# A change to a kernel

A Trainium2 kernel in raw Bass. Each change is traced through the code before it is run; then its result is given, and at the end why.

## The inputs

From the reference program:

~~~python
kernel_name = 'mk_gnn_preln_d2_gnn_r8_f8fe67'
~~~

The reference program's inputs, by name, type and shape:

~~~text
x: float32 [6250, 256]
src: int32 [100000]
dst: int32 [100000]
edge_type_2: int32 [100000]
L0_gnn_mask_embed: float32 [256]
L0_gnn_Wl: float32 [3, 256, 256]
L0_gnn_Wr: float32 [3, 256, 256]
L0_gnn_b: float32 [3, 256]
L0_gnn_gamma: float32 [3, 256]
L0_gnn_beta: float32 [3, 256]
L0_gnn_rmean: float32 [3, 256]
L0_gnn_rvar: float32 [3, 256]
L1_gnn_W_rel: float32 [2, 256, 256]
L1_gnn_b_rel: float32 [2, 256]
L1_gnn_W_ih: float32 [1024, 256]
L1_gnn_b_ih: float32 [1024]
L1_gnn_b_hh: float32 [1024]
L1_gnn_W1: float32 [128, 256]
L1_gnn_b1: float32 [128]
L1_gnn_W2: float32 [128, 128]
L1_gnn_b2: float32 [128]
L1_gnn_W3: float32 [256, 128]
L1_gnn_b3: float32 [256]
~~~

## The kernel

This version passes the check below. Parts that the changes do not touch are left out, as marked.

~~~python
from contextlib import ExitStack
import concourse.bass as bass
from concourse import mybir
F32 = mybir.dt.float32
I32 = mybir.dt.int32
ALU = mybir.AluOpType
ACT = mybir.ActivationFunctionType
N, E, D = 6250, 100000, 256
P = 128
KD = D // P
TN = 125
TILES = N // TN
EP, EC = 125, E // 125
GROUP = 16
HALF = GROUP // 2
CHUNKS = -(-(E // P + TILES) // GROUP) * GROUP
GROUPS = CHUNKS // GROUP
BLOCKS = -(-CHUNKS // P)
CP = BLOCKS * P
LEAD = GROUPS - TILES
W = D + 1
CROW = CP // 2
STAGED = 2 * (GROUPS + 1)
PS = 4
LAYERS = 3
EPS = 1e-5
SRC_BITS = 13
DST_SHIFT, REL_SHIFT = SRC_BITS, 2 * SRC_BITS
BIG = float(1 << 20)
XB = 5
STEPS = TILES // XB
COUNTS = 7
COUNTS_V = 21
assert TN * TILES == N and EP * EC == E and CHUNKS * P >= E + TILES * P and LEAD >= 1
PE_AT = [(4, 6), (2, 4), (2, 4, 12, 13, 15), (2, 4, 12, 13, 14)]
DVE_AT = [(0, 1, 2, 8), (0, 7), (0, 1, 5, 6, 7, 9, 10), (0, 9, 10, 15)]
HOT_AT = (3, 12)
def gnn(nc, x, src, dst, rel, mask_embed, Wl, Wr, b, gamma, beta, rmean, rvar,
        WrelT, b_rel, WihT, b_ih, b_hh, W1T, b1, W2T, b2, W3T, b3, out):
    ctx = ExitStack()
    with ctx:
        ctx.enter_context(nc.allow_non_contiguous_dma(reason="bias columns and row ends: a few elements"))
        def sb(name, shape, dt=F32):
            return ctx.enter_context(nc.sbuf_tensor(name, shape, dt))
        def sem(name):
            return ctx.enter_context(nc.semaphore(name))
        rec_dram = nc.dram_tensor("rec_dram", (E + P,), I32, kind="Internal").ap()
        slot_dram = nc.dram_tensor("slot_dram", (CP * P,), I32, kind="Internal").ap()
        H = [nc.dram_tensor(f"h{i}_dram", (N, D), F32, kind="Internal").ap() for i in range(LAYERS)]
        X1 = nc.dram_tensor("x1_dram", (N, D), F32, kind="Internal").ap()
        MSG = nc.dram_tensor("msg_dram", (2 * N, D), F32, kind="Internal").ap()
        ident = sb("ident", [P, P])
        ones = sb("ones", [P, P])
        tri = sb("tri", [P, P])
        node_iota = sb("node_iota", [P, TN])
        slot_iota = sb("slot_iota", [P, P])
# ... lines 57 to 61 left out
        eps_col = sb("eps_col", [P, 1])
        wl = sb("wl", [P, LAYERS, KD, D])
        wr = sb("wr", [P, LAYERS, KD, D])
        bn = sb("bn", [P, 2, LAYERS * D])
        bnrow = sb("bnrow", [1, 3, LAYERS * D])
# ... lines 67 to 70 left out
        bihc = sb("bihc", [P, 2, 8])
# ... lines 72 to 76 left out
        idx0 = sb("idx0", [P, CP], I32)
        idx1 = sb("idx1", [P, CP], I32)
        dloc = sb("dloc", [P, CP])
# ... lines 80 to 83 left out
        rows = sb("rows", [P, GROUP, W])
# ... lines 85 to 107 left out
        bad = sb("bad", [EP, 3])
# ... lines 109 to 113 left out
        info = sb("info", [P, BLOCKS, 3])
# ... lines 115 to 118 left out
        lnm = sb("lnm", [TN, TILES, 3])
# ... lines 120 to 125 left out
        xs = acc[0:TN, 0:TILES * D].rearrange("p (t d) -> p t d", d=D)
        rows_flat = rows[:, :, :].rearrange("p g w -> p (g w)")
        u_f = rows_flat[:, 0:3 * CP].rearrange("p (k c) -> p k c", k=3)
        u_rel = rows_flat[:, 3 * CP:4 * CP].bitcast(I32)
# ... lines 130 to 137 left out
        u_src = hot_i[:, 0:CP]
        u_dst = hot_i[:, CP:2 * CP]
# ... lines 140 to 159 left out
        N_WTS = len(weights)
        N_CONST = 15
        def bank(name):
            return ctx.enter_context(nc.psum_tensor(name, [P, 512], F32))
        ps = [bank(f"ps{i}") for i in range(PS)]
        pA, pB, pC, pD = bank("pA"), bank("pB"), bank("pC"), bank("pD")
        s_const = sem("s_const")
        s_wts = sem("s_wts")
# ... lines 168 to 170 left out
        s_rec_out = sem("s_rec_out")
        s_dv = sem("s_dv")
        s_pe = sem("s_pe")
# ... lines 174 to 185 left out
        s_unp = sem("s_unp")
        s_turn = sem("s_turn")
        s_x = [sem(f"s_x{q}") for q in range(STEPS)]
        s_lnstat = sem("s_lnstat")
        s_lnsq = sem("s_lnsq")
        s_lnr = sem("s_lnr")
        s_lnh = sem("s_lnh")
        s_h0 = sem("s_h0")
        s_cnt_v = sem("s_cnt_v")
        s_cnt_a = sem("s_cnt_a")
        s_counted = sem("s_counted")
        s_mask = sem("s_mask")
        s_bn = sem("s_bn")
        s_bnsq = sem("s_bnsq")
        s_table = sem("s_table")
        s_held_v = sem("s_held_v")
        s_held_s = sem("s_held_s")
        s_held_g = sem("s_held_g")
# ... lines 204 to 206 left out
        s_sum = sem("s_sum")
        s_acc0 = sem("s_acc0")
        s_acc = sem("s_acc")
        def dense_sems(n):
            names = ("loaded", "xloaded", "deg", "res", "scaled", "tr", "trc", "z", "new", "stored", "stored2", "msgfree",
                     "var", "sd", "rstd", "norm", "trh", "trhc", "y1", "y1c", "y2", "y2c",
                     "gates", "gatec", "cell", "cellt", "hid", "w1", "w1c", "w2", "w2c")
            return {k: sem(f"s_{n}_{k}") for k in names}
        S = dense_sems("dense")
        block = ctx.enter_context(nc.Block())
        BASE = {L: L * TILES for L in range(LAYERS + 1)}
        def tile_rows(t):
            return bass.ds(t * TN, TN)
        def sp_load(sp, L, t, S):
            if L < LAYERS:
                sp.dma_start(ht[0:TN, :], H[L][tile_rows(t), :]).then_inc(S["loaded"], 16)
            else:
                sp.dma_start(xt[0:TN, :], X1[tile_rows(t), :]).then_inc(S["loaded"], 16)
            if L == LAYERS - 1:
                sp.dma_start(xt[0:TN, :], x[tile_rows(t), :]).then_inc(S["xloaded"], 16)
# ... lines 227 to 245 left out
        def sp_dense(sp, L, S):
            sp_load(sp, L, 0, S)
            if L == LAYERS - 1:
                sp.sem_inc(S["msgfree"], 1)
            with sp.Fori(0, TILES - 1) as t:
                sp_store(sp, L, t, S, True)
            sp_store(sp, L, TILES - 1, S, False)
# ... lines 253 to 256 left out
            def degree():
                v.tensor_scalar(deg[0:TN, :], acc[0:TN, bass.ds(t * W + D, 1)], 1.0, None, ALU.max)\
                    .then_inc(S["deg"], 1)
            def inverse():
                v.wait_ge(S["deg"], t * 2 + 1)
                v.reciprocal(inv, deg[0:TN, :]).then_inc(S["deg"], 1)
            def scale():
                if L == 0:
                    v.wait_ge(S["deg"], t * 2 + 2)
                if L < LAYERS:
                    v.tensor_scalar(aggn[0:TN, :], a, inv, None, ALU.mult).then_inc(S["scaled"], 1)
                else:
                    v.tensor_copy(aggn[0:TN, :], a).then_inc(S["scaled"], 1)
            def old():
                v.wait_ge(S["loaded"], t * 16 + 16 * (n + 1))
                v.wait_ge(S["xloaded"], t * 16 + 16)
                v.tensor_tensor(xt[0:TN, :], ht[0:TN, :], xt[0:TN, :], ALU.add).then_inc(S["res"], 1)
# ... lines 274 to 288 left out
            def stats():
                v.wait_ge(S["new"], t + (n + 1))
                v.bn_stats(stat[0:TN, 0:6], x1t[0:TN, :]).then_inc(S["var"], 1)
            def variance():
                v.wait_ge(S["var"], t * 2 + 1)
                v.sem_inc(s_held_v, 1)
                v.bn_aggr(stat[0:TN, 6:8], stat[0:TN, 0:6]).then_inc(S["var"], 1)
            def rstd():
                v.wait_ge(S["sd"], t + 1)
                v.reciprocal(stat[0:TN, 9:10], stat[0:TN, 8:9]).then_inc(S["rstd"], 1)
            def norm():
                v.wait_ge(S["rstd"], t + 1)
                v.tensor_scalar(hn[0:TN, :], x1t[0:TN, :], stat[0:TN, 6:7], stat[0:TN, 9:10],
                                ALU.subtract, ALU.mult).then_inc(S["norm"], 1)
            def cells():
                v.wait_ge(S["gatec"], t + 1)
                v.tensor_tensor(cell[:, 0, :, :], gate[:, 0:2, :], gate[:, 2:4, :], ALU.mult)\
                    .then_inc(S["cell"], 1)
            def hidden():
                v.wait_ge(S["cellt"], t + 1)
                v.tensor_tensor(cell[:, 0, :, :], gate[:, 4:6, :], cell[:, 1, :, :], ALU.mult)\
                    .then_inc(S["hid"], 1)
# ... lines 311 to 317 left out
        def act_turned(a, L, t, S):
            a.wait_ge(S["tr"], t + (BASE[L] + 1))
            k = 4 if L < LAYERS else 2
            a.copy(tT[:, 0:k, :], pA[:, 0:k * TN].rearrange("p (k n) -> p k n", k=k)).then_inc(S["trc"], 1)
        def act_sd(a, t, S):
            a.wait_ge(S["var"], t * 2 + 2)
            a.activation(stat[0:TN, 8:9], stat[0:TN, 7:8], ACT.Sqrt, bias=eps_col[0:TN, :])\
                .then_inc(S["sd"], 1)
        def act_turned_h(a, t, S):
            a.wait_ge(S["trh"], t + 1)
            a.activation(tT[:, 0:2, :], pA[:, 0:2 * TN].rearrange("p (k n) -> p k n", k=2), ACT.Relu)\
                .then_inc(S["trhc"], 1)
        def act_y1(a, t, S):
            a.wait_ge(S["y1"], t + 1)
            for q in range(4):
                i = a.activation(y1[:, q, :], pC[:, q * TN:(q + 1) * TN], ACT.Relu,
                                 bias=brelc[:, q // 2, q % 2:q % 2 + 1])
            i.then_inc(S["y1c"], 1)
        def act_y2(a, t, S):
            a.wait_ge(S["msgfree"], t + 1)
            a.wait_ge(S["y2"], t + 1)
            a.activation(msg[0:TN, :, :], pD[0:TN, :].rearrange("p (r d) -> p r d", r=2), ACT.Relu)\
                .then_inc(S["y2c"], 1)
        def act_gates(a, t, S):
            a.wait_ge(S["gates"], t + 1)
            for q, (c, f) in enumerate(((0, ACT.Sigmoid), (1, ACT.Sigmoid), (4, ACT.Tanh),
                                        (5, ACT.Tanh), (6, ACT.Sigmoid), (7, ACT.Sigmoid))):
                p = pB[:, q * TN:(q + 1) * TN] if q < 4 else pC[:, (q - 4) * TN:(q - 3) * TN]
                i = a.activation(gate[:, q, :], p, f, bias=bihc[:, 0, c:c + 1])
            i.then_inc(S["gatec"], 1)
            a.wait_ge(S["cell"], t + 1)
            a.activation(cell[:, 1, :, :], cell[:, 0, :, :], ACT.Tanh).then_inc(S["cellt"], 1)
        def act_mlp(a, t, S, k):
            a.wait_ge(S[f"w{k}"], t + 1)
            a.activation(z12[:, k - 1, :], pD[:, (k - 1) * P:(k - 1) * P + TN], ACT.Relu,
                         bias=b12[:, k - 1:k]).then_inc(S[f"w{k}c"], 1)
        def pe_turn(pe, L, t, S):
            n = BASE[L]
            pe.wait_ge(S["scaled"], t + (n + 1))
            if L < LAYERS:
                pe.wait_ge(S["loaded"], t * 16 + 16 * (n + 1))
            for k in range(4 if L < LAYERS else 2):
                frm = aggn if k < 2 else ht
                i = pe.transpose(pA[:, k * TN:(k + 1) * TN], frm[0:TN, (k % 2) * P:(k % 2 + 1) * P],
                                 ident[0:TN, 0:TN])
            i.then_inc(S["tr"], 1)
        def pe_z(pe, L, t, S):
            pe.wait_ge(S["trc"], t + (BASE[L] + 1))
            for k in range(4):
                w = (wl if k < 2 else wr)[:, L, k % 2, :]
                pe.matmul(pB[0:TN, 0:D], tT[:, k, :], w, start=(k == 0), stop=False)
            pe.matmul(pB[0:TN, 0:D], ones[0:1, 0:TN], bnrow[0:1, 0, L * D:(L + 1) * D],
                      start=False, stop=True).then_inc(S["z"], 1)
        def pe_turn_h(pe, t, S):
            pe.wait_ge(S["norm"], t + 1)
            for k in range(2):
                i = pe.transpose(pA[:, k * TN:(k + 1) * TN], hn[0:TN, k * P:(k + 1) * P], ident[0:TN, 0:TN])
            i.then_inc(S["trh"], 1)
        def pe_y1(pe, t, S):
            pe.wait_ge(S["trhc"], t + 1)
            for q in range(4):
                r, m = q // 2, q % 2
                for k in range(2):
                    i = pe.matmul(pC[:, q * TN:(q + 1) * TN], wrel[:, r, k, m * P:(m + 1) * P],
                                  tT[:, k, :], start=(k == 0), stop=(k == 1))
            i.then_inc(S["y1"], 1)
        def pe_y2(pe, t, S):
            pe.wait_ge(S["y1c"], t + 1)
            for r in range(2):
                o = pD[0:TN, r * D:(r + 1) * D]
                for k in range(2):
                    pe.matmul(o, y1[:, 2 * r + k, :], wrel[:, r, k, :], start=(k == 0), stop=False)
                i = pe.matmul(o, ones[0:1, 0:TN], brelr[0:1, r, :], start=False, stop=True)
            i.then_inc(S["y2"], 1)
        def pe_gates(pe, t, S):
            pe.wait_ge(S["trc"], t + (BASE[LAYERS] + 1))
            for q, c in enumerate((0, 1, 4, 5, 6, 7)):
                o = pB[:, q * TN:(q + 1) * TN] if q < 4 else pC[:, (q - 4) * TN:(q - 3) * TN]
                for k in range(2):
                    i = pe.matmul(o, wih[:, k, c * P:(c + 1) * P], tT[:, k, :],
                                  start=(k == 0), stop=(k == 1))
            i.then_inc(S["gates"], 1)
        def pe_w1(pe, t, S):
            pe.wait_ge(S["hid"], t + 1)
            for k in range(2):
                i = pe.matmul(pD[:, 0:TN], w1[:, k, :], cell[:, 0, k, :], start=(k == 0), stop=(k == 1))
            i.then_inc(S["w1"], 1)
        def pe_w2(pe, t, S):
            pe.wait_ge(S["w1c"], t + 1)
            pe.matmul(pD[:, P:P + TN], w2[:, :], z12[:, 0, :], start=True, stop=True).then_inc(S["w2"], 1)
        def pe_w3(pe, t, S):
            pe.wait_ge(S["w2c"], t + 1)
            pe.matmul(pB[0:TN, 0:D], z12[:, 1, :], w3[:, :], start=True, stop=False)
            pe.matmul(pB[0:TN, 0:D], ones[0:1, 0:TN], b3r[0:1, :], start=False, stop=True)\
                .then_inc(S["z"], 1)
        def pe_stages(pe, L, t, S):
            if L < LAYERS - 1:
                return [lambda: pe_turn(pe, L, t, S), lambda: pe_z(pe, L, t, S)]
            if L == LAYERS - 1:
                return [lambda: pe_turn(pe, L, t, S), lambda: pe_z(pe, L, t, S),
                        lambda: pe_turn_h(pe, t, S), lambda: pe_y1(pe, t, S), lambda: pe_y2(pe, t, S)]
            return [lambda: pe_turn(pe, L, t, S), lambda: pe_gates(pe, t, S),
                    lambda: pe_w1(pe, t, S), lambda: pe_w2(pe, t, S), lambda: pe_w3(pe, t, S)]
        @block.sync
        def _(sp):
            sp.dma_start(e_dst[:, :], dst.rearrange("(p c) -> p c", c=EC)).then_inc(s_edges, 16)
            sp.dma_start(e_next[0:EP - 1, :], dst.rearrange("(p c) -> p c", c=EC)[1:EP, 0:1])\
                .then_inc(s_edges, 16)
            sp.dma_start(e_src[:, :], src.rearrange("(p c) -> p c", c=EC)).then_inc(s_edges, 16)
            sp.dma_start(e_rel[:, :], rel.rearrange("(p c) -> p c", c=EC)).then_inc(s_edges, 16)
            xv = x.rearrange("(q t p) d -> q p t d", p=TN, t=XB)
            hv = H[0].rearrange("(q t p) d -> q p t d", p=TN, t=XB)
            for q in range(STEPS):
                sp.dma_start(xs[:, q * XB:(q + 1) * XB, :], xv[q, :, :, :]).then_inc(s_x[q], 16)
            sp.wait_ge(s_rec, 1)
            sp.dma_start(rec_dram[0:E].rearrange("(p c) -> p c", c=EC), e_rec[:, :]).then_inc(s_rec_out, 16)
            sp.wait_ge(s_const, N_CONST)
            sp.dma_start(rec_dram[E:E + P].rearrange("(a d) -> a d", a=1), zero_i[0:1, :])\
                .then_inc(s_rec_out, 16)
            for to, frm in weights:
                sp.dma_start(to, frm).then_inc(s_wts, 16)
            for q in range(STEPS):
                sp.wait_ge(s_lnh, q + 1)
                sp.dma_start(hv[q, :, :, :], xs[:, q * XB:(q + 1) * XB, :]).then_inc(s_h0, 16)
            sp.wait_ge(s_h0, 16 * STEPS)
            sp.dma_start(H[0][0:1, :], mask_embed.rearrange("(a d) -> a d", a=1)).then_inc(s_mask, 16)
            sp.wait_ge(s_mask, 16)
            sp.wait_ge(s_flags, 1)
            unsorted = sp.value_load(flags[0:1, 0:1], min_val=0, max_val=1)
            with sp.If(unsorted > 0):
                sv = slot_dram.rearrange("(j p c) -> j p c", p=P, c=P)
# ... lines 449 to 458 left out
        def _(g):
            g.memset(ones[:, :], 1.0).then_inc(s_const, 1)
            g.memset(ident[:, :], 0.0).then_inc(s_const, 1)
            g.memset(eps_col[:, :], EPS).then_inc(s_const, 1)
            g.memset(zero_i[:, :], 0).then_inc(s_const, 1)
            g.wait_ge(s_const, 4)
# ... lines 465 to 468 left out
            def iota(ap, pattern, base, cm):
                g.iota(ap, pattern=pattern, base=base, channel_multiplier=cm,
                       allow_small_or_imprecise_dtypes=True).then_inc(s_const, 1)
            iota(bound[:, :], [[TN, TILES + 1]], 0, 0)
            iota(bound_a[:, :], [[-2 * TN, TILES + 1]], 1, 0)
# ... lines 474 to 482 left out
            with g.If(unsorted > 0):
                g.wait_ge(s_fill, 16 * BLOCKS)
                with g.Fori(0, EC // 8) as c:
                    g.wait_ge(s_stage, c * 2 + 2)
                    g.sem_inc(s_held_g, 1)
                    for k in range(8):
                        g.indirect_dma_start(
                            slot_dram.rearrange("(n a) -> n a", a=1),
                            bass.IndirectOffsetOnAxis(st_pos[:, k:k + 1], 0),
                            st_rec[:, k:k + 1], None).then_inc(s_scat, 16)
                    g.wait_ge(s_scat, c * 128 + 128)
                    g.nop().then_inc(s_posr, 1)
                g.nop().then_inc(s_scat_all, 1)
            with g.If(unsorted == 0):
                g.wait_ge(s_rec_out, 32)
                for j in range(BLOCKS):
                    g.indirect_dma_start(blk[:, j, :], None, rec_dram.rearrange("(n a) -> n a", a=1),
                                         bass.IndirectOffsetOnAxis(run_start[:, j:j + 1], 0))\
                        .then_inc(s_run, 16)
                g.wait_ge(s_run, 16 * BLOCKS)
                g.nop().then_inc(s_blk, 16)
            g.wait_ge(s_mask, 16)
            for L in range(LAYERS + 1):
                if L > 0:
                    g.wait_ge(S["stored"], 16 * BASE[L])
# ... lines 508 to 519 left out
        def _(a):
            a.wait_ge(s_edges, 64)
            a.copy(e_f[:, :], e_dst[:, :]).then_inc(s_float, 1)
            a.wait_ge(s_const, N_CONST)
            a.wait_ge(s_float, 1)
            a.nop().then_inc(s_cnt_a, 2)
            with a.Fori(0, (TILES - 1 - COUNTS_V) // COUNTS) as c:
                for k in range(COUNTS):
# ... lines 528 to 531 left out
                        a.wait_ge(s_cnt_a, c * COUNTS + (k + 1))
                    a.activation(below_a[k % 2], e_f[:, :], ACT.Sign, bias=bound_a[0:EP, bass.ds(t, 1)],
                                 scale=2.0, accum_out=cntb[:, bass.ds(t, 1)]).then_inc(s_cnt_a, 1)
            for q in range(STEPS):
                t = slice(q * XB, (q + 1) * XB)
                a.wait_ge(s_lnstat, q + 1)
                a.activation(lnm[:, t, 2:3], lnm[:, t, 1:2], ACT.Sqrt, bias=eps_col[0:TN, :])\
                    .then_inc(s_lnsq, 1)
                a.wait_ge(s_lnr, q + 1)
                for k in range(q * XB, (q + 1) * XB):
                    i = a.activation(xs[:, k, :], xs[:, k, :], ACT.Relu,
                                     bias=lnm[:, k, 0:1], scale=lnm[:, k, 2:3])
                i.then_inc(s_lnh, 1)
            a.wait_ge(s_wts, 16 * N_WTS)
            a.activation(bn[:, 0, :], bn[:, 0, :], ACT.Sqrt, bias=eps_col[:, :]).then_inc(s_bnsq, 1)
            a.wait_ge(s_flags, 1)
            unsorted = a.value_load(flags[0:1, 0:1], min_val=0, max_val=1)
            late = a.value_load(flags[0:1, 1:2], min_val=0, max_val=1)
            with a.If(unsorted > 0):
                a.wait_ge(s_pos, 1)
                with a.Fori(0, EC // 8) as c:
                    a.wait_ge(s_posr, c + 1)
                    a.copy(st_pos[:, :], pos_i[:, bass.ds(c * 8, 8)]).then_inc(s_stage, 1)
                    a.copy(st_rec[:, :], e_rec[:, bass.ds(c * 8, 8)]).then_inc(s_stage, 1)
            a.wait_ge(s_table, 1)
            for L in range(LAYERS + 1):
                idx = idx0 if L < LAYERS else idx1
                def stage(i, h, L=L, idx=idx):
                    a.wait_ge(s_sum, i * GROUP + (L * CHUNKS + (h + 1) * HALF))
                    a.copy(idx_st[:, h * HALF:(h + 1) * HALF],
                           idx[:, bass.ds(i * GROUP + h * HALF, HALF)]).then_inc(s_idx, 1)
                def early(t):
                    act_turned(a, L, t, S)
                    if L == LAYERS - 1:
                        act_sd(a, t, S)
                    if L == LAYERS:
                        act_gates(a, t, S)
                def middle(t):
                    if L == LAYERS - 1:
                        act_turned_h(a, t, S)
                        act_y1(a, t, S)
                    if L == LAYERS:
                        act_mlp(a, t, S, 1)
                        act_mlp(a, t, S, 2)
                def last(t):
                    if L == LAYERS - 1:
                        act_y2(a, t, S)
                a.wait_ge(s_sum, L * CHUNKS + GROUP)
                if L > 0:
                    a.wait_ge(s_idx, L * STAGED)
                stage(0, 0)
                stage(0, 1)
                for i in range(LEAD):
                    stage(i + 1, 0)
                    stage(i + 1, 1)
                with a.If(late == 0):
# ... lines 588 to 602 left out
        def _(v):
            dv = 0
            def step(i):
                nonlocal dv
                i.then_inc(s_dv, 1)
                dv += 1
            def own():
                v.wait_ge(s_dv, dv)
            v.wait_ge(s_edges, 64)
            step(v.tensor_scalar(e_rec[:, :], e_dst[:, :], DST_SHIFT, None, ALU.logical_shift_left))
# ... lines 613 to 640 left out
            def norm_stats(q):
                v.wait_ge(s_x[q], 16)
                for t in range(q * XB, (q + 1) * XB):
                    step(v.bn_stats(lns[:, t, :], xs[:, t, :]))
                own()
                for t in range(q * XB, (q + 1) * XB):
                    i = v.bn_aggr(lnm[:, t, 0:2], lns[:, t, :])
                i.then_inc(s_lnstat, 1)
            def norm_scales(q):
                t = slice(q * XB, (q + 1) * XB)
                v.wait_ge(s_lnsq, q + 1)
                step(v.reciprocal(lnm[:, t, 2:3], lnm[:, t, 2:3]))
                own()
                v.scalar_tensor_tensor(lnm[:, t, 0:1], lnm[:, t, 0:1], -1.0, lnm[:, t, 2:3],
                                       ALU.mult, ALU.mult).then_inc(s_lnr, 1)
# ... lines 656 to 671 left out
            norm_scales(0)
            v.wait_ge(s_pe, 2)
            step(v.tensor_copy(tl[:, 4:5], pA[0:TILES, 4:5]))
            own()
# ... lines 676 to 684 left out
            v.scalar_tensor_tensor(belong[:, :], chunk_iota[:, :], tl[:, 4:5], belong[:, :],
                                   ALU.is_ge, ALU.mult).then_inc(s_chunks, 1)
            norm_scales(1)
            norm_stats(2)
            v.wait_ge(s_pe, 3)
            step(v.tensor_copy(info[:, :, :], pA[:, 0:3 * BLOCKS].rearrange("p (j c) -> p j c", c=3)))
            step(v.tensor_scalar(flags[0:1, 1:2], pA[0:1, 32:33], 0.0, None, ALU.is_gt))
# ... lines 692 to 695 left out
            own()
            v.tensor_scalar(flags[0:1, 0:1], flagf[0:1, 2:3], 0.0, None, ALU.is_gt).then_inc(s_dv, 1)
            dv += 1
            step(v.tensor_tensor(info[:, :, 2], info[:, :, 2], info[:, :, 1], ALU.subtract))
            step(v.tensor_scalar(run_start[:, :], info[:, :, 1], float(E), None, ALU.min))
            own()
            v.nop().then_inc(s_flags, 1)
            for h in range(2):
                step(v.tensor_scalar(toff[0:1, h * CROW:(h + 1) * CROW], (pB, pC)[h][0:1, 0:CROW],
                                     float(TILES * W), None, ALU.add))
                step(v.tensor_scalar(keep[:, h * CROW:(h + 1) * CROW], (ps[0], ps[1])[h][:, 0:CROW], -1.0, 1.0,
                                     ALU.mult, ALU.add))
            for q in range(3, STEPS):
                norm_stats(q)
                norm_scales(q - 1)
            norm_scales(STEPS - 1)
            v.wait_ge(s_dv, dv)
            unsorted = v.value_load(flags[0:1, 0:1], min_val=0, max_val=1)
            late = v.value_load(flags[0:1, 1:2], min_val=0, max_val=1)
            with v.If(unsorted > 0):
# ... lines 716 to 720 left out
                v.wait_ge(s_scan_pe, 1)
                v.tensor_scalar(slot0[:, :], pA[0:EP, 0:TILES], -1.0, None, ALU.add).then_inc(s_scan, 1)
                v.wait_ge(s_scan, 4)
                with v.Fori(0, TILES) as t:
# ... lines 725 to 727 left out
                    v.scalar_tensor_tensor(e_tmp[:, :], e_f[:, :], bound[0:EP, bass.ds(t + 1, 1)],
                                           e_tmp[:, :], ALU.is_lt, ALU.mult).then_inc(s_scan, 1)
                    v.wait_ge(s_scan, t * 5 + 6)
                    v.tensor_tensor_scan(e_scan[:, :], ones[0:EP, 0:1].to_broadcast([EP, EC]), e_tmp[:, :],
                                         slot0[:, bass.ds(t, 1)], ALU.mult, ALU.add).then_inc(s_scan, 1)
                    v.wait_ge(s_scan, t * 5 + 7)
                    v.tensor_tensor(e_scan[:, :], e_scan[:, :], e_tmp[:, :], ALU.mult).then_inc(s_scan, 1)
                    v.wait_ge(s_scan, t * 5 + 8)
                    v.tensor_tensor(pos_f[:, :], pos_f[:, :], e_scan[:, :], ALU.add).then_inc(s_scan, 1)
                    v.wait_ge(s_scan, t * 5 + 9)
                v.tensor_copy(pos_i[:, :], pos_f[:, :]).then_inc(s_pos, 1)
                v.nop().then_inc(s_posr, 1)
            v.wait_ge(s_blk, 16)
            bf = blk[:, :, :].rearrange("p j c -> p (j c)")
            step(v.tensor_scalar(u_src[:, :], bf, (1 << SRC_BITS) - 1, None, ALU.bitwise_and))
            step(v.tensor_scalar(u_dst[:, :], bf, DST_SHIFT, (1 << SRC_BITS) - 1,
                                 ALU.logical_shift_right, ALU.bitwise_and))
            step(v.tensor_scalar(u_rel[:, :], bf, REL_SHIFT, None, ALU.logical_shift_right))
            own()
            for j in range(BLOCKS):
                step(v.tensor_scalar(u_f[:, 2, j * P:(j + 1) * P], slot_iota[:, :], info[:, j, 2:3], BIG,
                                     ALU.is_ge, ALU.mult))
            step(v.scalar_tensor_tensor(u_f[:, 1, :], u_rel[:, :], float(N), u_src[:, :], ALU.mult, ALU.add))
            step(v.tensor_copy(u_f[:, 0, :], u_src[:, :]))
            own()
            for j in range(BLOCKS):
                c = slice(j * P, (j + 1) * P)
                step(v.scalar_tensor_tensor(u_f[:, 2, c], u_dst[:, c], info[:, j, 0:1], u_f[:, 2, c],
                                            ALU.subtract, ALU.add))
            own()
            v.nop().then_inc(s_unp, 1)
            v.wait_ge(s_bnsq, 1)
            step(v.reciprocal(bn[:, 0, :], bn[:, 0, :]))
            own()
            step(v.tensor_tensor(bn[:, 1, :], bn[:, 1, :], bn[:, 0, :], ALU.mult))
            step(v.tensor_tensor(bnrow[0:1, 0, :], bnrow[0:1, 0, :], bnrow[0:1, 1, :], ALU.subtract))
            own()
            step(v.tensor_tensor(bnrow[0:1, 0, :], bnrow[0:1, 0, :], bn[0:1, 1, :], ALU.mult))
            own()
            step(v.tensor_tensor(bnrow[0:1, 0, :], bnrow[0:1, 0, :], bnrow[0:1, 2, :], ALU.add))
            for w in (wl, wr):
                for k in range(KD):
                    step(v.tensor_tensor(w[:, :, k, :], w[:, :, k, :],
                                         bn[:, 1, :].rearrange("p (l d) -> p l d", d=D), ALU.mult))
            step(v.tensor_tensor(bihc[:, 0, :], bihc[:, 0, :], bihc[:, 1, :], ALU.add))
            n = 0
            for k, to in enumerate((idx0, idx1, dloc)):
                for h in range(2):
                    c = slice(512 * h, min(512 * (h + 1), CP))
                    v.wait_ge(s_turn, n + 1)
                    i = v.tensor_copy(to[:, c], (ps + [pA, pB])[n][:, 0:c.stop - c.start])
                    n += 1
                    i.then_inc(s_dv, 1)
                    dv += 1
            v.wait_ge(s_dv, dv)
            v.memset(rows[:, :, D:W], 1.0).then_inc(s_sum, GROUP)
            v.wait_ge(s_sum, GROUP)
            v.nop().then_inc(s_table, 1)
            v.nop().then_inc(s_acc0, PS)
            v.nop().then_inc(s_acc, PS)
            for L in range(LAYERS + 1):
                def offsets(i):
                    _, offs = nc.values_load_multi_w_load_instructions(
                        toff[0:1, bass.ds(i * GROUP, GROUP)], engines=(mybir.EngineType.DVE,),
                        min_val=0, max_val=TILES * W,
                        skip_runtime_bounds_check_because="the table is made of offsets of tiles")
                    return offs
                def hot(i, h, L=L):
                    v.wait_ge(s_sum, i * GROUP + (L * CHUNKS + (h + 1) * HALF))
                    v.tensor_tensor(
                        onehot[:, h * HALF:(h + 1) * HALF, :],
                        node_iota[:, :].unsqueeze(1).to_broadcast([P, HALF, TN]),
                        dloc[:, bass.ds(i * GROUP + h * HALF, HALF)].unsqueeze(2)
                        .to_broadcast([P, HALF, TN]), ALU.is_equal).then_inc(s_hot, 1)
                def add(i, u, offs, L=L):
                    v.wait_ge(s_sum, i * GROUP + (L * CHUNKS + GROUP + u + 1))
                    for s_part, c0, c1 in ((s_acc0, 0, P), (s_acc, P, W)):
                        v.wait_ge(s_part, i * GROUP + (L * CHUNKS + PS + u))
                        a = acc[0:TN, bass.ds(offs[u] + c0, c1 - c0)]
                        v.scalar_tensor_tensor(a, a, keep[0:TN, bass.ds(i * GROUP + u, 1)],
                                               ps[u % PS][0:TN, c0:c1], ALU.mult, ALU.add)\
                            .then_inc(s_part, 1)
                def group(i, todo, L=L):
                    offs = offsets(i)
                    for u in range(GROUP):
                        add(i, u, offs)
                        if u == HOT_AT[0]:
                            hot(i, 1)
                        if u == HOT_AT[1]:
                            hot(i + 1, 0)
                        if todo and u in DVE_AT[L]:
                            todo[DVE_AT[L].index(u)]()
                if L > 0:
                    v.wait_ge(s_hot, L * (2 * GROUPS + 1))
                v.wait_ge(s_sum, L * CHUNKS + GROUP)
                hot(0, 0)
                for i in range(LEAD):
                    group(i, None)
                with v.If(late == 0):
                    with v.Fori(0, TILES) as t:
                        v.wait_ge(s_acc0, t * GROUP + (LEAD * GROUP + L * CHUNKS + PS))
                        v.wait_ge(s_acc, t * GROUP + (LEAD * GROUP + L * CHUNKS + PS))
                        group(t + LEAD, dve_stages(v, L, t, S))
                with v.If(late > 0):
                    with v.Fori(0, TILES) as t:
                        group(t + LEAD, None)
                    v.wait_ge(s_acc0, (L + 1) * CHUNKS + PS)
                    v.wait_ge(s_acc, (L + 1) * CHUNKS + PS)
                    with v.Fori(0, TILES) as t:
                        for stage in dve_stages(v, L, t, S):
                            stage()
        @block.tensor
        def _(pe):
# ... lines 841 to 843 left out
            pe.matmul(pA[0:TILES, 1:2], cntb[:, 1:TILES + 1], ones[0:EP, 0:1], start=True, stop=True)\
                .then_inc(s_pe, 1)
            pe.wait_ge(s_chunks, 1)
            pe.matmul(pA[0:TILES, 4:5], tri[0:TILES, 0:TILES], tl[:, 3:4], start=True, stop=True)\
                .then_inc(s_pe, 1)
            pe.wait_ge(s_chunks, 2)
            for j in range(BLOCKS):
                pe.matmul(pA[:, 3 * j:3 * j + 3], belong[:, j * P:(j + 1) * P], vals[:, :],
                          start=True, stop=True)
            pe.matmul(pA[:, 32:33], ones[0:TILES, :], tl[:, 6:7], start=True, stop=True)
            pe.matmul(pA[:, 34:36], ones[0:EP, :], bad[:, 0:2], start=True, stop=True)
            for h in range(2):
                c = slice(h * CROW, (h + 1) * CROW)
                pe.matmul((pB, pC)[h][0:1, 0:CROW], tile_p[:, 1:2], belong[:, c], start=True, stop=True)
                i = pe.matmul(ps[h][:, 0:CROW], ones[0:TILES, :], first[:, c], start=True, stop=True)
            i.then_inc(s_pe, 1)
            pe.wait_ge(s_flags, 1)
            unsorted = pe.value_load(flags[0:1, 0:1], min_val=0, max_val=1)
# ... lines 862 to 864 left out
                pe.matmul(pA[0:EP, 0:TILES], tri[0:EP, 0:EP], ncnt[:, :], start=True, stop=False)
                pe.matmul(pA[0:EP, 0:TILES], ones[0:TILES, 0:EP], diag[:, :], start=False, stop=True)\
                    .then_inc(s_scan_pe, 1)
            pe.wait_ge(s_wts, 16 * N_WTS)
            pe.wait_ge(s_unp, 1)
            n = 0
            for k in range(3):
                for h in range(2):
                    c0, c1 = 512 * h, min(512 * (h + 1), CP)
                    for c in range(c0, c1, P):
                        i = pe.transpose((ps + [pA, pB])[n][:, c - c0:c - c0 + P], u_f[:, k, c:c + P],
                                         ident[:, :])
                    i.then_inc(s_turn, 1)
                    n += 1
            pe.wait_ge(s_table, 1)
            for L in range(LAYERS + 1):
                def product(i, u, L=L):
                    if u % HALF == 0:
                        pe.wait_ge(s_hot, i * 2 + (L * (2 * GROUPS + 1) + u // HALF + 1))
                    pe.wait_ge(s_rows[u], i * 16 + 16 * (L * GROUPS + 1))
                    pe.wait_ge(s_acc, i * GROUP + (L * CHUNKS + u + 1))
                    pe.matmul(ps[u % PS][0:TN, 0:W], onehot[:, u, :], rows[:, u, :], start=True, stop=True)\
                        .then_inc(s_sum, 1)
                with pe.Fori(0, LEAD) as i:
                    for u in range(GROUP):
                        product(i, u)
                with pe.If(late == 0):
                    with pe.Fori(0, TILES) as t:
                        todo = pe_stages(pe, L, t, S)
                        for u in range(GROUP):
# ... lines 895 to 904 left out
_NAMES = ["x", "src", "dst", "edge_type_2", "L0_gnn_mask_embed", "L0_gnn_Wl", "L0_gnn_Wr", "L0_gnn_b",
# ... lines 906 to 908 left out
_TURNED = ("L1_gnn_W_rel", "L1_gnn_W_ih", "L1_gnn_W1", "L1_gnn_W2", "L1_gnn_W3")
def kernel(**inputs):
# ... lines 911 to 916 left out
    for name in _NAMES:
# ... lines 918 to 922 left out
        args.append(nc.dram_tensor(f"in_{name}_dram", a.shape, _mybir.dt.from_np(a.dtype),
                                   kind="ExternalInput").ap())
    args.append(nc.dram_tensor("out_0_dram", (N, D), _mybir.dt.float32, kind="ExternalOutput").ap())
# ... lines 926 to 929 left out
~~~

## The check

Each version is built for the chip and then run in the instruction-level simulator with its race detector on. The run must end, and the outputs must be finite and agree with the reference within bounds. A version can fail by a data race, a semaphore race, a deadlock, NaN or inf, wrong values, a read of memory that it has not written, or a refusal by the build. The simulator fills memory that was never written with NaN and refuses most reads of bytes that still belong to an earlier tile.

## Change 1, to the kernel above

~~~diff
--- before.py
+++ after.py
@@ -26,14 +26,15 @@
 EPS = 1e-5
 SRC_BITS = 13
 DST_SHIFT, REL_SHIFT = SRC_BITS, 2 * SRC_BITS
-BIG = float(1 << 20)
+EMPTY = float(1 << 20)
 XB = 5
 STEPS = TILES // XB
 COUNTS = 7
 COUNTS_V = 21
-assert TN * TILES == N and EP * EC == E and CHUNKS * P >= E + TILES * P and LEAD >= 1
+assert TN * TILES == N and EP * EC == E and CHUNKS * P >= E + TILES * P and LEAD >= 2
 PE_AT = [(4, 6), (2, 4), (2, 4, 12, 13, 15), (2, 4, 12, 13, 14)]
 DVE_AT = [(0, 1, 2, 8), (0, 7), (0, 1, 5, 6, 7, 9, 10), (0, 9, 10, 15)]
+BN_AT = (0, 2, 5, 7, 9, 11)
 HOT_AT = (3, 12)
 def gnn(nc, x, src, dst, rel, mask_embed, Wl, Wr, b, gamma, beta, rmean, rvar,
         WrelT, b_rel, WihT, b_ih, b_hh, W1T, b1, W2T, b2, W3T, b3, out):
@@ -190,14 +191,16 @@
         s_lnsq = sem("s_lnsq")
         s_lnr = sem("s_lnr")
         s_lnh = sem("s_lnh")
-        s_h0 = sem("s_h0")
+        s_h0 = [sem("s_h0_first"), sem("s_h0_rest")]
         s_cnt_v = sem("s_cnt_v")
         s_cnt_a = sem("s_cnt_a")
         s_counted = sem("s_counted")
         s_mask = sem("s_mask")
         s_bn = sem("s_bn")
         s_bnsq = sem("s_bnsq")
-        s_table = sem("s_table")
+        s_idx0 = sem("s_idx0")
+        s_idx1 = sem("s_idx1")
+        s_bnready = sem("s_bnready")
         s_held_v = sem("s_held_v")
         s_held_s = sem("s_held_s")
         s_held_g = sem("s_held_g")
@@ -438,10 +441,11 @@
                 sp.dma_start(to, frm).then_inc(s_wts, 16)
             for q in range(STEPS):
                 sp.wait_ge(s_lnh, q + 1)
-                sp.dma_start(hv[q, :, :, :], xs[:, q * XB:(q + 1) * XB, :]).then_inc(s_h0, 16)
-            sp.wait_ge(s_h0, 16 * STEPS)
-            sp.dma_start(H[0][0:1, :], mask_embed.rearrange("(a d) -> a d", a=1)).then_inc(s_mask, 16)
-            sp.wait_ge(s_mask, 16)
+                sp.dma_start(hv[q, :, :, :], xs[:, q * XB:(q + 1) * XB, :]).then_inc(s_h0[min(q, 1)], 16)
+                if q == 1:
+                    sp.wait_ge(s_h0[0], 16)
+                    sp.dma_start(H[0][0:1, :], mask_embed.rearrange("(a d) -> a d", a=1)).then_inc(s_mask, 16)
+            sp.wait_ge(s_rec_out, 32)
             sp.wait_ge(s_flags, 1)
             unsorted = sp.value_load(flags[0:1, 0:1], min_val=0, max_val=1)
             with sp.If(unsorted > 0):
@@ -501,6 +505,7 @@
                         .then_inc(s_run, 16)
                 g.wait_ge(s_run, 16 * BLOCKS)
                 g.nop().then_inc(s_blk, 16)
+            g.wait_ge(s_h0[1], 16 * (STEPS - 1))
             g.wait_ge(s_mask, 16)
             for L in range(LAYERS + 1):
                 if L > 0:
@@ -532,16 +537,18 @@
                         a.wait_ge(s_cnt_a, c * COUNTS + (k + 1))
                     a.activation(below_a[k % 2], e_f[:, :], ACT.Sign, bias=bound_a[0:EP, bass.ds(t, 1)],
                                  scale=2.0, accum_out=cntb[:, bass.ds(t, 1)]).then_inc(s_cnt_a, 1)
-            for q in range(STEPS):
-                t = slice(q * XB, (q + 1) * XB)
-                a.wait_ge(s_lnstat, q + 1)
-                a.activation(lnm[:, t, 2:3], lnm[:, t, 1:2], ACT.Sqrt, bias=eps_col[0:TN, :])\
-                    .then_inc(s_lnsq, 1)
-                a.wait_ge(s_lnr, q + 1)
-                for k in range(q * XB, (q + 1) * XB):
-                    i = a.activation(xs[:, k, :], xs[:, k, :], ACT.Relu,
-                                     bias=lnm[:, k, 0:1], scale=lnm[:, k, 2:3])
-                i.then_inc(s_lnh, 1)
+            for q in range(STEPS + 1):
+                if q < STEPS:
+                    t = slice(q * XB, (q + 1) * XB)
+                    a.wait_ge(s_lnstat, q + 1)
+                    a.activation(lnm[:, t, 2:3], lnm[:, t, 1:2], ACT.Sqrt, bias=eps_col[0:TN, :])\
+                        .then_inc(s_lnsq, 1)
+                if q > 0:
+                    a.wait_ge(s_lnr, q)
+                    for k in range((q - 1) * XB, q * XB):
+                        i = a.activation(xs[:, k, :], xs[:, k, :], ACT.Relu,
+                                         bias=lnm[:, k, 0:1], scale=lnm[:, k, 2:3])
+                    i.then_inc(s_lnh, 1)
             a.wait_ge(s_wts, 16 * N_WTS)
             a.activation(bn[:, 0, :], bn[:, 0, :], ACT.Sqrt, bias=eps_col[:, :]).then_inc(s_bnsq, 1)
             a.wait_ge(s_flags, 1)
@@ -553,7 +560,7 @@
                     a.wait_ge(s_posr, c + 1)
                     a.copy(st_pos[:, :], pos_i[:, bass.ds(c * 8, 8)]).then_inc(s_stage, 1)
                     a.copy(st_rec[:, :], e_rec[:, bass.ds(c * 8, 8)]).then_inc(s_stage, 1)
-            a.wait_ge(s_table, 1)
+            a.wait_ge(s_idx0, 1)
             for L in range(LAYERS + 1):
                 idx = idx0 if L < LAYERS else idx1
                 def stage(i, h, L=L, idx=idx):
@@ -577,10 +584,18 @@
                     if L == LAYERS - 1:
                         act_y2(a, t, S)
                 a.wait_ge(s_sum, L * CHUNKS + GROUP)
+                if L == LAYERS:
+                    a.wait_ge(s_idx1, 2)
                 if L > 0:
                     a.wait_ge(s_idx, L * STAGED)
                 stage(0, 0)
                 stage(0, 1)
+                if L == 0:
+                    for h in range(2):
+                        c = slice(512 * h, min(512 * (h + 1), CP))
+                        a.wait_ge(s_turn, 5 + h)
+                        i = a.copy(idx1[:, c], (pA, pB)[h][:, 0:c.stop - c.start])
+                        i.then_inc(s_idx1, 1)
                 for i in range(LEAD):
                     stage(i + 1, 0)
                     stage(i + 1, 1)
@@ -700,15 +715,16 @@
             step(v.tensor_scalar(run_start[:, :], info[:, :, 1], float(E), None, ALU.min))
             own()
             v.nop().then_inc(s_flags, 1)
+            for q in range(3, STEPS):
+                norm_stats(q)
+                norm_scales(q - 1)
+            norm_scales(STEPS - 1)
+            v.wait_ge(s_pe, 4)
             for h in range(2):
                 step(v.tensor_scalar(toff[0:1, h * CROW:(h + 1) * CROW], (pB, pC)[h][0:1, 0:CROW],
                                      float(TILES * W), None, ALU.add))
                 step(v.tensor_scalar(keep[:, h * CROW:(h + 1) * CROW], (ps[0], ps[1])[h][:, 0:CROW], -1.0, 1.0,
                                      ALU.mult, ALU.add))
-            for q in range(3, STEPS):
-                norm_stats(q)
-                norm_scales(q - 1)
-            norm_scales(STEPS - 1)
             v.wait_ge(s_dv, dv)
             unsorted = v.value_load(flags[0:1, 0:1], min_val=0, max_val=1)
             late = v.value_load(flags[0:1, 1:2], min_val=0, max_val=1)
@@ -737,54 +753,67 @@
                     v.wait_ge(s_scan, t * 5 + 9)
                 v.tensor_copy(pos_i[:, :], pos_f[:, :]).then_inc(s_pos, 1)
                 v.nop().then_inc(s_posr, 1)
+            def turned(n, to, h):
+                nonlocal dv
+                c = slice(512 * h, min(512 * (h + 1), CP))
+                v.wait_ge(s_turn, n)
+                v.tensor_copy(to[:, c], ps[n - 1][:, 0:c.stop - c.start]).then_inc(s_dv, 1)
+                dv += 1
             v.wait_ge(s_blk, 16)
             bf = blk[:, :, :].rearrange("p j c -> p (j c)")
             step(v.tensor_scalar(u_src[:, :], bf, (1 << SRC_BITS) - 1, None, ALU.bitwise_and))
+            own()
+            v.tensor_copy(u_f[:, 0, :], u_src[:, :]).then_inc(s_unp, 1)
             step(v.tensor_scalar(u_dst[:, :], bf, DST_SHIFT, (1 << SRC_BITS) - 1,
                                  ALU.logical_shift_right, ALU.bitwise_and))
             step(v.tensor_scalar(u_rel[:, :], bf, REL_SHIFT, None, ALU.logical_shift_right))
-            own()
+            turned(1, idx0, 0)
+            turned(2, idx0, 1)
+            own()
+            v.nop().then_inc(s_idx0, 1)
             for j in range(BLOCKS):
-                step(v.tensor_scalar(u_f[:, 2, j * P:(j + 1) * P], slot_iota[:, :], info[:, j, 2:3], BIG,
+                step(v.tensor_scalar(u_f[:, 1, j * P:(j + 1) * P], slot_iota[:, :], info[:, j, 2:3], EMPTY,
                                      ALU.is_ge, ALU.mult))
-            step(v.scalar_tensor_tensor(u_f[:, 1, :], u_rel[:, :], float(N), u_src[:, :], ALU.mult, ALU.add))
-            step(v.tensor_copy(u_f[:, 0, :], u_src[:, :]))
             own()
             for j in range(BLOCKS):
                 c = slice(j * P, (j + 1) * P)
-                step(v.scalar_tensor_tensor(u_f[:, 2, c], u_dst[:, c], info[:, j, 0:1], u_f[:, 2, c],
+                step(v.scalar_tensor_tensor(u_f[:, 1, c], u_dst[:, c], info[:, j, 0:1], u_f[:, 1, c],
                                             ALU.subtract, ALU.add))
             own()
             v.nop().then_inc(s_unp, 1)
-            v.wait_ge(s_bnsq, 1)
-            step(v.reciprocal(bn[:, 0, :], bn[:, 0, :]))
-            own()
-            step(v.tensor_tensor(bn[:, 1, :], bn[:, 1, :], bn[:, 0, :], ALU.mult))
-            step(v.tensor_tensor(bnrow[0:1, 0, :], bnrow[0:1, 0, :], bnrow[0:1, 1, :], ALU.subtract))
-            own()
-            step(v.tensor_tensor(bnrow[0:1, 0, :], bnrow[0:1, 0, :], bn[0:1, 1, :], ALU.mult))
-            own()
-            step(v.tensor_tensor(bnrow[0:1, 0, :], bnrow[0:1, 0, :], bnrow[0:1, 2, :], ALU.add))
-            for w in (wl, wr):
-                for k in range(KD):
+            v.scalar_tensor_tensor(u_f[:, 2, :], u_rel[:, :], float(N), u_src[:, :], ALU.mult, ALU.add)\
+                .then_inc(s_unp, 1)
+            turned(3, dloc, 0)
+            turned(4, dloc, 1)
+            own()
+            v.wait_ge(s_turn, 6)
+            v.memset(rows[:, :, D:W], 1.0).then_inc(s_sum, GROUP)
+            v.wait_ge(s_sum, GROUP)
+            v.nop().then_inc(s_acc0, PS)
+            v.nop().then_inc(s_acc, PS)
+            def batch_norms():
+                third = [slice(l * D, (l + 1) * D) for l in range(LAYERS)]
+                def inverse(c):
+                    step(v.reciprocal(bn[:, 0, c], bn[:, 0, c]))
+                def scales():
+                    own()
+                    step(v.tensor_tensor(bn[:, 1, :], bn[:, 1, :], bn[:, 0, :], ALU.mult))
+                def bias(k, other, op):
+                    own()
+                    step(v.tensor_tensor(bnrow[0:1, 0, :], bnrow[0:1, 0, :], other, op))
+                def scaled(w, k):
+                    own()
                     step(v.tensor_tensor(w[:, :, k, :], w[:, :, k, :],
                                          bn[:, 1, :].rearrange("p (l d) -> p l d", d=D), ALU.mult))
-            step(v.tensor_tensor(bihc[:, 0, :], bihc[:, 0, :], bihc[:, 1, :], ALU.add))
-            n = 0
-            for k, to in enumerate((idx0, idx1, dloc)):
-                for h in range(2):
-                    c = slice(512 * h, min(512 * (h + 1), CP))
-                    v.wait_ge(s_turn, n + 1)
-                    i = v.tensor_copy(to[:, c], (ps + [pA, pB])[n][:, 0:c.stop - c.start])
-                    n += 1
-                    i.then_inc(s_dv, 1)
-                    dv += 1
-            v.wait_ge(s_dv, dv)
-            v.memset(rows[:, :, D:W], 1.0).then_inc(s_sum, GROUP)
-            v.wait_ge(s_sum, GROUP)
-            v.nop().then_inc(s_table, 1)
-            v.nop().then_inc(s_acc0, PS)
-            v.nop().then_inc(s_acc, PS)
+                def biases():
+                    step(v.tensor_tensor(bihc[:, 0, :], bihc[:, 0, :], bihc[:, 1, :], ALU.add))
+                v.wait_ge(s_bnsq, 1)
+                return [lambda c=c: inverse(c) for c in third] + [
+                    scales,
+                    lambda: bias(0, bnrow[0:1, 1, :], ALU.subtract),
+                    lambda: bias(1, bn[0:1, 1, :], ALU.mult),
+                    lambda: bias(2, bnrow[0:1, 2, :], ALU.add)] + [
+                    lambda w=w, k=k: scaled(w, k) for w in (wl, wr) for k in range(KD)] + [biases]
             for L in range(LAYERS + 1):
                 def offsets(i):
                     _, offs = nc.values_load_multi_w_load_instructions(
@@ -807,7 +836,7 @@
                         v.scalar_tensor_tensor(a, a, keep[0:TN, bass.ds(i * GROUP + u, 1)],
                                                ps[u % PS][0:TN, c0:c1], ALU.mult, ALU.add)\
                             .then_inc(s_part, 1)
-                def group(i, todo, L=L):
+                def group(i, todo=(), at=()):
                     offs = offsets(i)
                     for u in range(GROUP):
                         add(i, u, offs)
@@ -815,22 +844,29 @@
                             hot(i, 1)
                         if u == HOT_AT[1]:
                             hot(i + 1, 0)
-                        if todo and u in DVE_AT[L]:
-                            todo[DVE_AT[L].index(u)]()
+                        if u in at:
+                            todo[at.index(u)]()
                 if L > 0:
                     v.wait_ge(s_hot, L * (2 * GROUPS + 1))
                 v.wait_ge(s_sum, L * CHUNKS + GROUP)
                 hot(0, 0)
-                for i in range(LEAD):
-                    group(i, None)
+                if L == 0:
+                    todo = batch_norms()
+                    half = len(todo) // 2
+                    group(0, todo[:half], BN_AT)
+                    group(1, todo[half:], BN_AT)
+                    own()
+                    v.nop().then_inc(s_bnready, 1)
+                for i in range(2 if L == 0 else 0, LEAD):
+                    group(i)
                 with v.If(late == 0):
                     with v.Fori(0, TILES) as t:
                         v.wait_ge(s_acc0, t * GROUP + (LEAD * GROUP + L * CHUNKS + PS))
                         v.wait_ge(s_acc, t * GROUP + (LEAD * GROUP + L * CHUNKS + PS))
-                        group(t + LEAD, dve_stages(v, L, t, S))
+                        group(t + LEAD, dve_stages(v, L, t, S), DVE_AT[L])
                 with v.If(late > 0):
                     with v.Fori(0, TILES) as t:
-                        group(t + LEAD, None)
+                        group(t + LEAD)
                     v.wait_ge(s_acc0, (L + 1) * CHUNKS + PS)
                     v.wait_ge(s_acc, (L + 1) * CHUNKS + PS)
                     with v.Fori(0, TILES) as t:
@@ -851,7 +887,7 @@
                 pe.matmul(pA[:, 3 * j:3 * j + 3], belong[:, j * P:(j + 1) * P], vals[:, :],
                           start=True, stop=True)
             pe.matmul(pA[:, 32:33], ones[0:TILES, :], tl[:, 6:7], start=True, stop=True)
-            pe.matmul(pA[:, 34:36], ones[0:EP, :], bad[:, 0:2], start=True, stop=True)
+            pe.matmul(pA[:, 34:36], ones[0:EP, :], bad[:, 0:2], start=True, stop=True).then_inc(s_pe, 1)
             for h in range(2):
                 c = slice(h * CROW, (h + 1) * CROW)
                 pe.matmul((pB, pC)[h][0:1, 0:CROW], tile_p[:, 1:2], belong[:, c], start=True, stop=True)
@@ -865,10 +901,9 @@
                 pe.matmul(pA[0:EP, 0:TILES], tri[0:EP, 0:EP], ncnt[:, :], start=True, stop=False)
                 pe.matmul(pA[0:EP, 0:TILES], ones[0:TILES, 0:EP], diag[:, :], start=False, stop=True)\
                     .then_inc(s_scan_pe, 1)
-            pe.wait_ge(s_wts, 16 * N_WTS)
-            pe.wait_ge(s_unp, 1)
             n = 0
             for k in range(3):
+                pe.wait_ge(s_unp, k + 1)
                 for h in range(2):
                     c0, c1 = 512 * h, min(512 * (h + 1), CP)
                     for c in range(c0, c1, P):
@@ -876,7 +911,6 @@
                                          ident[:, :])
                     i.then_inc(s_turn, 1)
                     n += 1
-            pe.wait_ge(s_table, 1)
             for L in range(LAYERS + 1):
                 def product(i, u, L=L):
                     if u % HALF == 0:
@@ -888,6 +922,9 @@
                 with pe.Fori(0, LEAD) as i:
                     for u in range(GROUP):
                         product(i, u)
+                if L == 0:
+                    pe.wait_ge(s_bnready, 1)
+                    pe.wait_ge(s_idx1, 2)
                 with pe.If(late == 0):
                     with pe.Fori(0, TILES) as t:
                         todo = pe_stages(pe, L, t, S)
~~~

### Trace

1. The diff, hunk by hunk.
   - BIG becomes EMPTY, LEAD must be >= 2, and BN_AT is new.
   - `s_h0` becomes a pair. `s_table` gives way to `s_idx0`, `s_idx1` and `s_bnready`.
   - SP: the x stores split over `s_h0[0]` and `s_h0[1]`, the mask store moves to q == 1, and SP's waits on `s_h0` (all) and `s_mask` give way to `s_rec_out` 32.
   - GpSimd: a wait on `s_h0[1]` is added.
   - ACT: the norm loop is skewed by one step. It waits on `s_idx0`, copies idx1 from pA and pB, and waits on `s_idx1` at L == 3.
   - DVE: toff/keep move behind `s_pe` 4. The unpacking is reordered (u_f rows 0, 1, 2 are now idx0, dloc, idx1). Batch norm work moves into groups 0 and 1. `group` gets a new signature.
   - PE: one more `s_pe` increment, `s_unp` waits per k, no `s_wts` or `s_table` wait, and new waits on `s_bnready` and `s_idx1`.

2. Constants. E // P = 781, plus 50 is 831, so CHUNKS = 832, GROUPS = 52, LEAD = 2, BLOCKS = 7, CP = 896 and CROW = 448. The new assertion holds with 2.

3. Mask and x stores. q = 0 raises `s_h0[0]` to 16; q = 1..9 raise `s_h0[1]` to 144, which is `16 * (STEPS - 1)`. Both waits are for full totals. The mask store to `H[0][0:1, :]` follows `sp.wait_ge(s_h0[0], 16)`, so it is ordered after the only store that covers row 0. GpSimd waits for 144 and for `s_mask` 16 before its gathers.

4. Who else reads H[0]? `sp_dense(sp, 0, S)` begins with `sp_load(sp, L, 0, S)`, which issues `sp.dma_start(ht[0:TN, :], H[L][tile_rows(t), :])`: for t = 0, rows 0..124 of H[0]. Rows 1..124 come from the q = 0 store, whose semaphore SP has waited for. Row 0 comes from the mask store, and its completion shows in `s_mask`. The old code had `sp.wait_ge(s_mask, 16)` on SP; the new code has none there.

5. Could another SP wait carry that order? `s_lnh` up to 10 comes from ACT, whose norm loop never looks at `s_mask`. `s_rec_out` 32 comes from two other DMAs. `s_flags` is raised by DVE before the remaining norms. Only GpSimd waits on `s_mask`, and SP waits on nothing downstream of that wait in the printed lines before the load. In the unsorted branch too, the scatters precede GpSimd's mask wait. The Trainium skill's DMA page says two DMAs through one engine or queue are not ordered, and that a reader of earlier DMA data must wait on its completion semaphore. Sharing SP's queue therefore does not close this. Lines 449 to 458, between the If and the GpSimd block, are left out, so a wait there is not visible. On the printed lines the read of row 0 is unordered with its write.

6. Later tiles. Their ht reload is in `sp_store`, partly left out. Use of tile t by the transposes needs sums made from GpSimd's gathers, which come after both waits. The suspicion is confined to tile 0.

7. ACT skew. DVE's norm_scales(0) needs `s_lnsq` 1, given at trip 0. Trip 1 takes `s_lnstat` 2, gives `s_lnsq` 2, then waits `s_lnr` 1. In the middle, trip 5 gives `s_lnsq` 6 before waiting `s_lnr` 5. DVE runs norm_stats(5) and then norm_scales(4), which needs only `s_lnsq` 5. Trip 9 gives 10, and trip 10 waits `s_lnr` 10 from norm_scales(9). There is no cycle.

8. `s_pe`. The pA matmul to columns 34:36 now gives 3 and the final ps[1] matmul gives 4. The TensorE page states that matmuls complete in program order, so at 3 every pA result read by DVE is present. The pB, ps[0] and ps[1] readers wait for 4.

9. Transposes. `s_unp` 1 comes on the copy to u_f[0], after an `own()` that covers the toff/keep reads of pB, ps[0] and ps[1]. The banks are then ps[0], ps[1] (idx0), ps[2], ps[3] (dloc) and pA, pB (idx1), with `s_turn` 1..6. `turned(n, ...)` reads `ps[n - 1]`, which matches for n = 1..4. `s_unp` 2 follows an `own()` over both u_f[1] writes. The third increment rides on the u_f[2] write, whose inputs u_rel and u_src were covered earlier.

10. Overlays. rows overlays u_f and u_rel. `v.wait_ge(s_turn, 6)` precedes the memset and implies that all transposes, and through `s_unp` 3 the last reader of u_rel and u_src, have finished. Gathers need `s_idx`, which needs `s_sum` 16 from that memset. The onehot writes come later still.

11. idx1. ACT waits `s_turn` 5 and 6 and copies pA and pB to I32, exact integers below 2^24. PE waits `s_idx1` 2 before any dense turn uses pA or pB. The lead products use only ps banks, which the `own()` before `s_acc` frees.

12. Batch norm. The list has 3 + 1 + 3 + 4 + 1 = 12 items, six per group, and BN_AT has six places. Each dependent item starts with `own()`. DVE waits `s_bnsq`, which follows ACT's full `s_wts` wait, and PE reaches the weights only after `s_bnready`, so the dropped `s_wts` wait is carried through.

13. Deadlock over the lead. Group 1 makes hot(2, 0), which waits `s_sum` 40, that is 24 products. PE issues 32 before waiting `s_bnready`. ACT's stage(2, 1) waits 48 = 16 + 32. The waits are met.

14. Weighing. Everything traced closes except the ht load of tile 0 against the mask store into H[0] row 0. In time the store will probably have landed, so the values may well be right, but no printed wait orders the pair, and the race detector looks for exactly that. The left-out SP lines are the uncertainty. The forecast is a data race on H[0].

Verdict before the run: it fails with a data race (chance of passing: 36 in 100).

### Result

The version failed with a data race.

~~~text
RaceCondition: Single-core race (core 0)
READ(h0_dram) without proper synchronization with prior op WRITE(h0_dram) that updates s_mask to 16, but this READ only waited on s_mask >= 0. Both are SDMA packets (numbered per (queue, engine) ring, over the whole run, in the order their producers registered them): prior is packets on HWDGE queue of SP (qSPDynamicHW) engines 0,1,2,3,4,5,6,7,8,9,10,11,12,13,14,15 (#37 on engine 0); current is packets on HWDGE queue of SP (qSPDynamicHW) engines 0,1,2,3,4 (#46 on engine 0): the two DMAs spray these bytes over their engines differently (or the simulator does not know which engine moves which byt [cut]
Prior Instruction I-94 :  SP DMACopy wait:S[s_h0_first]>=16 out=[dt.float32@h0_dram_set:[[16, 16], [1, 16]]] in=[dt.float32@in_L0_gnn_mask_embed_dram_set:[[16, 16], [1, 16]]] queue=qSPDynamicHW mode=Copy oob_is_err=True cce_op=AluOpType.bypass single_packet=False ant_dge_precooked=False  update:S[s_mask]+=16
Current Instruction I-136 :  SP DMACopy out=[dt.float32@ht_set:[[256, 125], [1, 256]]] in=[dt.float32@h0_dram_set:[[256, 125], [1, 256]]] queue=qSPDynamicHW mode=Copy oob_is_err=True cce_op=AluOpType.bypass single_packet=False ant_dge_precooked=True  update:S[s_dense_loaded]+=16
~~~

## Trying a fix

Steps 4 and 5 found it: I-94 is the mask store, `s_mask` its 16, I-136 the tile 0 load into `ht`, still at `s_mask >= 0`. Ring numbers #37 and #46 give no order, and the message is cut. SP must wait before its branches, covering every later load.

~~~diff
--- before.py
+++ after.py
@@ -447,4 +447,5 @@
                     sp.dma_start(H[0][0:1, :], mask_embed.rearrange("(a d) -> a d", a=1)).then_inc(s_mask, 16)
             sp.wait_ge(s_rec_out, 32)
+            sp.wait_ge(s_mask, 16)
             sp.wait_ge(s_flags, 1)
             unsorted = sp.value_load(flags[0:1, 0:1], min_val=0, max_val=1)
~~~

`s_mask` receives 16 once, from a store that waits only for `s_h0[0]`, and SP has issued every x store before the new wait, so no cycle arises. Tile 0 is then ordered after both writers of its rows. Later tiles likely reload after transposes that follow GpSimd's wait on `s_h0[1]`. A second race in the reordered DVE or left-out lines could still appear, but the printed counts close, so a pass is favoured. Chance of passing: 83 in 100.

The patched version passed the check.

The run confirms that one `s_mask` wait on SP orders the load, and it bears out the guess about later tiles on the path that ran; the patched version was not run on a chip. The patch cures the fault but gives up SP's freedom to enter its unsorted branch before the mask row lands. "Waits only for `s_h0[0]`" overlooks `sp.wait_ge(s_lnh, q + 1)`, passed earlier; no cycle follows.

## Why change 1 failed

The deciding rule is on the Trainium skill's DMA page: neither a shared engine nor a shared queue orders a DMA that reads what an earlier DMA wrote. Before the change, SP's own `sp.wait_ge(s_mask, 16)` protected the load.

By that page a chip has the hazard too: tile 0 could take a stale row 0. The eight x stores issued in between order nothing.

The trace in hindsight. Steps 4 and 5 decided it. The result also settles the doubt over the left-out lines 449 to 458: nothing there ordered the pair on the path that ran.

Step 6 leans on `sp_store` and calls it partly left out; in fact none of its body is printed, only the calls to it. The patched version passes without an SP wait on `s_h0[1]`, so on the path that ran the later tiles were ordered by other waits, as step 6 argues. The counts recompute: 9 stores give 144, the list has 12 batch-norm items, hot(2, 0) waits for 40 (24 products), and stage(2, 1) waits for 48.

To carry over. When the completion wait of a DMA store is moved or removed, look for every later access to the stored bytes, on the same queue or any other, that the wait had ordered; a wait on another engine covers only what follows it there or depends on it.
